# A change to a kernel

A Trainium2 kernel in Tile. Each change is traced through the code before it is run; then its result is given, and at the end why.

## The inputs

From the reference program:

~~~python
kernel_name = 'mk_gnn_resnorm_d1_gnn_r8_db2771'
_drawn_inputs = setup_inputs
def setup_inputs(seed: int=0):
    np.random.seed(seed)
    _w = jnp.asarray
    def _rec_inputs():
        import jax
        import jax.numpy as jnp
        _gk = jax.random.key(seed)
        x = -0.000202 + 1 * jax.random.normal(jax.random.fold_in(_gk, 1), (6250, 128), jnp.float32)
        _s = jax.random.randint(jax.random.fold_in(_gk, 2), (100000,), 0, 6250, jnp.int32)
        _d = jax.random.randint(jax.random.fold_in(_gk, 3), (100000,), 0, 6250, jnp.int32)
        _loop = jnp.arange(6250, dtype=jnp.int32)
        src = jnp.concatenate([_s, _d, _loop])
        dst = jnp.concatenate([_d, _s, _loop])
        _o = jnp.argsort(dst, stable=True)
        src = src[_o]
        dst = dst[_o]
        edge_attr_128 = -6.47781e-05 + 0.999943 * jax.random.normal(jax.random.fold_in(_gk, 11), (206250, 128), jnp.float32)
        return (x, src, dst, edge_attr_128)
    x, src, dst, edge_attr_128 = _rec_inputs()
    def _L0_gnn_setup():
        import jax, jax.numpy as jnp
        import numpy as np
        N_NODES = 6250
        N_EDGES = 200000
        DIM_H = 128
        N_HEADS = 8
        OUT_DIM = DIM_H // N_HEADS
        key = jax.random.key(seed)
        ks = jax.random.split(key, 7)
        scale = 1.0 / np.sqrt(DIM_H)
        return {'h': jax.random.normal(ks[0], (N_NODES, DIM_H), dtype=jnp.float32), 'edge_attr': jax.random.normal(ks[1], (N_EDGES, DIM_H), dtype=jnp.float32), 'WQ': jax.random.normal(ks[2], (DIM_H, DIM_H), dtype=jnp.float32) * scale, 'WK': jax.random.normal(ks[3], (DIM_H, DIM_H), dtype=jnp.float32) * scale, 'WV': jax.random.normal(ks[4], (DIM_H, DIM_H), dtype=jnp.float32) * scale, 'WE': jax.random.normal(ks[5], (DIM_H, DIM_H), dtype=jnp.float32) * scale, 'edge_index': jax.random.randint(ks[6], (2, N_EDGES), 0, N_NODES, dtype=jnp.int64)}
    _L0_gnn_all = _L0_gnn_setup()
    _L0_gnn_in = {k: v for k, v in _L0_gnn_all.items() if k in ('WQ', 'WK', 'WV', 'WE')}
    del _L0_gnn_all
    return {'x': x, 'src': src, 'dst': dst, 'edge_attr_128': edge_attr_128, 'L0_gnn_WQ': _L0_gnn_in['WQ'], 'L0_gnn_WK': _L0_gnn_in['WK'], 'L0_gnn_WV': _L0_gnn_in['WV'], 'L0_gnn_WE': _L0_gnn_in['WE']}
def setup_inputs(seed=0):
    import zlib
    import numpy as np
    out = dict(_drawn_inputs(seed))
    spreads = {}
    factors = {}
    for name, (base, spread) in spreads.items():
        noise = np.random.default_rng([zlib.crc32(name.encode()), seed]).standard_normal(out[name].shape)
        drawn = base * np.exp(spread * noise) if base else spread * noise
        out[name] = jnp.asarray(drawn.astype(out[name].dtype))
    for name, factor in factors.items():
        out[name] = (out[name] * factor).astype(out[name].dtype)
    return out
~~~

## The kernel

This version passes the check below. Parts that the changes do not touch are left out, as marked.

~~~python
from contextlib import ExitStack
import concourse.bass as bass
import concourse.tile as tile
from concourse import mybir
from concourse.bass import ds
from concourse._compat import with_exitstack
F32 = mybir.dt.float32
I32 = mybir.dt.int32
BF16 = mybir.dt.bfloat16
U8 = mybir.dt.uint8
AF = mybir.ActivationFunctionType
ALU = mybir.AluOpType
AX = mybir.AxisListType
P = 128
N, E, D, H, DH = 6250, 206250, 128, 8, 16
NT = (E + P - 1) // P
EPAD = NT * P
B = 4
G = 4
HW = 64
HALF = 16
DRIFT = 24
LEFT, RIGHT = 43, 128
XC = LEFT + N + RIGHT
MW = D + H
CH = 8
GB = 13
XB = 12
LOCK = XB + 6
STEP = 3
GLEAD = 2
OHB = 3
TAIL = 8
NX = 7
LAST = NT - TAIL
QL = N // P
HEAD = 132
NG = (NT + G - 1) // G
AHEAD = 2
EB = 6
SLAG = 2
WT = 8
RC = 16
NJ = (NT + WT - 1) // WT
QW = 42
QP = 3
QROWS = QP * QW
QLOOK = 3
QREG = 16
COL0 = 26
COLP = (11, 5)
COLN = 8
COLV = 6
COLL = 8
RING = 4096
SUMS = 8
XT_AT = RING + P
NB = (N + P - 1) // P
def cut_batches():
    out, t = [], 0
    while t < NT:
        k = B
        if t >= NT - TAIL:
            k = 2 if NT - t > 3 else 1
        out.append(range(t, t + k))
        t += k
    return out
def column_tiles():
    batches = cut_batches()
    at = (COL0 + k * COLP[0] // COLP[1] for k in range(len(batches)))
    return [batches[b][-1] for b in at if b < len(batches) and batches[b][-1] < NT - TAIL - 4 * B]
def pair_of(t):
    return (t // (2 * G), t // G % 2) if t < LAST else (NT, 1)
def pair_start(k):
    return (2 * k * G * N + NT // 2) // NT - DRIFT
def window_start(t):
    k, half = pair_of(t)
    return QL * P + HW if k == NT else pair_start(k) + HALF * half
def q_built(j):
    return min(NB, (j * N // NJ + 3 * P - 1) // P)
@with_exitstack
def edge_attention(ctx: ExitStack, tc: tile.TileContext, x, xT, srcT, srcC, dstT, dstB, dst0, bnd, lo, eaT,
                   wq, wkv, we, out, kv, qtab, qs, relD):
    nc = tc.nc
    cp = ctx.enter_context(tc.tile_pool(name="const", bufs=1))
    xz = cp.tile([P, XC, 2], F32, name="xz")
    xT_sb = xz[:, :, 0]
    C0 = min(NT, HEAD)
    src_sb = [cp.tile([P, C0], I32, name="src0"), cp.tile([P, max(1, NT - C0)], I32, name="src1")]
    nc.sync.dma_start(src_sb[0], srcT[:, :C0])
    wkv_sb = cp.tile([D, 2 * D], F32, name="wkv_sb")
    nc.scalar.dma_start(wkv_sb, wkv)
    wq_sb = cp.tile([D, D], F32, name="wq_sb")
    we_sb = cp.tile([D, D], F32, name="we_sb")
    nc.scalar.dma_start(we_sb, we)
    nc.scalar.dma_start(wq_sb, wq)
    dst_sb = cp.tile([P, NT], I32, name="dst_sb")
    rel = dst_sb.bitcast(F32)
    ones = cp.tile([P, 1], F32, name="ones")
    nc.vector.memset(ones, 1.0)
    iota_f = cp.tile([P, P], F32, name="iota_f")
    shift = cp.tile([P, 3 * P], F32, name="shift")
    ident = cp.tile([P, P], F32, name="ident")
    onehots = [cp.tile([P, 2, B, P], F32, name=f"onehot{i}") for i in range(OHB)]
    cnt_i = cp.tile([1, 1], I32, name="cnt_i")
    batches = cut_batches()
    nbat = len(batches)
    col_batches = [t // B for t in column_tiles()]
    col_half = (len(col_batches) + 1) // 2
    col_at = cp.tile([col_half, 2, P], I32, name="col_at")
    def src_col(t):
        return src_sb[0][:, t:t + 1] if t < C0 else src_sb[1][:, t - C0:t - C0 + 1]
    with ExitStack() as fast:
        ip = fast.enter_context(tc.tile_pool(name="init", bufs=1))
        ep = fast.enter_context(tc.tile_pool(name="edges", bufs=EB))
        cuts = [XC * i // NX for i in range(NX + 1)]
        for i, (a, b) in enumerate(zip(cuts, cuts[1:])):
            st = ep.tile([P, CH * P], F32, name="ea")
            nc.sync.dma_start(st[:, :b - a], xT[:, a:b])
            if i % 2:
                nc.vector.tensor_copy(xT_sb[:, a:b], st[:, :b - a])
            else:
                nc.scalar.copy(xT_sb[:, a:b], st[:, :b - a])
        nc.scalar.dma_start(dst_sb[:, :C0], dstT[:, :C0])
        lo_sb = ip.tile([P, NG], I32, name="lo_sb")
        nc.scalar.dma_start(lo_sb, lo)
        io_i = ip.tile([P, 3 * P], I32, name="io_i")
        nc.gpsimd.iota(io_i, pattern=[[1, 3 * P]], base=-P, channel_multiplier=-1)
        io2 = ip.tile([P, P], I32, name="io2")
        nc.gpsimd.iota(io2, pattern=[[1, P]], base=0, channel_multiplier=0)
        nc.vector.tensor_scalar(shift[:HW], io_i[:HW], 0, None, op0=ALU.is_equal)
        nc.vector.tensor_scalar(shift[HW:], io_i[HW:], HALF - HW, None, op0=ALU.is_equal)
        nc.vector.tensor_scalar(ident, io_i[:, P:2 * P], 0, None, op0=ALU.is_equal)
        for h in range(2):
            for tl in onehots:
                nc.vector.memset(tl[:, h, :, HW - HW * h:P - HW * h], 0.0)
        nc.vector.tensor_copy(iota_f, io2)
        dB_sb = [ip.tile([P, WT * P], I32, name="dB_sb", bufs=1)]
        nc.scalar.dma_start(dB_sb[0][:min(P, NJ)], dstB[:min(P, NJ)])
        bnd_c = ip.tile([P, (NJ + P - 1) // P], I32, name="bnd_c")
        nc.scalar.dma_start(bnd_c, bnd[1:].rearrange("o (g p) -> p (o g)", p=P))
        starts = ip.tile([1, NJ], I32, name="starts")
        nc.scalar.dma_start(starts, dst0)
        bnd_r = ip.tile([1, NJ], I32, name="bnd_r")
        nc.scalar.dma_start(bnd_r, bnd[:1, :NJ])
        nc.vector.tensor_tensor(starts, starts, bnd_r, op=ALU.min)
        nc.vector.tensor_scalar(starts, starts, QP, None, op0=ALU.mult)
        third = ip.tile([P, 1], I32, name="third")
        nc.gpsimd.iota(third, pattern=[[0, 1]], base=0, channel_multiplier=21846)
        nc.vector.tensor_scalar(third, third, 16, None, op0=ALU.arith_shift_right)
        node = ip.tile([P, 1], F32, name="node")
        nc.vector.tensor_copy(node, third)
        cn = ip.tile([P, 16], F32, name="cn")
        nc.vector.memset(cn, 0.0)
        counts = []
        def count(rows, cl, vals, hi):
            nc.vector.tensor_scalar(cl, vals, 0.0, float(hi), op0=ALU.max, op1=ALU.min)
            nc.vector.tensor_tensor(cl, cl, vals, op=ALU.is_equal)
            nc.vector.tensor_reduce(cn[:rows, len(counts):len(counts) + 1], cl, axis=AX.X, op=ALU.add)
            counts.append(rows)
        def from_window(i):
            a, k = i * P, min(P, NJ - i * P)
            if i == len(dB_sb):
                dB_sb.append(ip.tile([P, WT * P], I32, name="dB_sb", bufs=1))
                nc.sync.dma_start(dB_sb[i][:k], dstB[a:a + k])
            d = dB_sb[i]
            w = ip.tile([P, 1], F32, name="wq0", bufs=2)
            nc.vector.tensor_tensor(w[:k], d[:k, :1], bnd_c[:k, i:i + 1], op=ALU.min)
            r = ip.tile([P, WT * P], BF16, name="relq", bufs=1)
            nc.vector.tensor_scalar(r[:k], d[:k], w[:k], None, op0=ALU.subtract)
            nc.sync.dma_start(relD[a:a + k], r[:k])
            cl = ep.tile([P, CH * P], F32, name="ea")
            count(k, cl[:k], r[:k], QW - 1)
        def relative(a, b):
            while a < b:
                g = a // G
                if a % G or b - a < G:
                    e = min(b, (g + 1) * G)
                    nc.vector.tensor_tensor(rel[:, a:e], dst_sb[:, a:e],
                                            lo_sb[:, g:g + 1].to_broadcast([P, e - a]), op=ALU.subtract)
                else:
                    e = b - (b - a) % G
                    k = (e - a) // G
                    nc.vector.tensor_tensor(
                        rel[:, a:e].rearrange("p (g t) -> p g t", t=G),
                        dst_sb[:, a:e].rearrange("p (g t) -> p g t", t=G),
                        lo_sb[:, g:g + k, None].to_broadcast([P, k, G]), op=ALU.subtract)
                a = e
        relative(0, C0)
        def late_loads():
            if NT > C0:
                nc.sync.dma_start(src_sb[1], srcT[:, C0:])
                nc.sync.dma_start(dst_sb[:, C0:], dstT[:, C0:])
        def count_inside():
            W = 4 * 2 * D
            for a in range(0, NT, W):
                e = min(NT, a + W)
                cl = ep.tile([P, CH * P], F32, name="ea")[:, :e - a]
                count(P, cl, rel[:, a:e], HW - 1)
            nc.vector.tensor_reduce(cn[:, :1], cn, axis=AX.X, op=ALU.add)
            pc = psT.tile([1, 1], F32, name="pc", tag="oT")
            nc.tensor.matmul(pc, cn[:, :1], ones, start=True, stop=True)
            nc.vector.tensor_copy(cnt_i, pc)
        gp = fast.enter_context(tc.tile_pool(name="gather", bufs=GB))
        wp = fast.enter_context(tc.tile_pool(name="work", bufs=3))
        sp = fast.enter_context(tc.tile_pool(name="sums", bufs=7))
        psE = fast.enter_context(tc.tile_pool(name="psE", bufs=1, space=bass.MemoryType.PSUM))
        psQ = fast.enter_context(tc.tile_pool(name="psQ", bufs=1, space=bass.MemoryType.PSUM))
        psT = fast.enter_context(tc.tile_pool(name="psT", bufs=2, space=bass.MemoryType.PSUM))
        psA = fast.enter_context(tc.tile_pool(name="psA", bufs=2, space=bass.MemoryType.PSUM))
        psX = fast.enter_context(tc.tile_pool(name="psX", bufs=1, space=bass.MemoryType.PSUM))
        iota_p = psX.tile([P, HW], F32, name="iota_p")
        exp_p = psX.tile([P, B, H], F32, name="exp_p")
        nc.vector.tensor_copy(iota_p, iota_f[:, :HW])
        def pair_bank(i, name, shape):
            pool, tag = ((psE, "eps"), (psT, "oT"), (psQ, "qps"), (psT, "oT"))[i % 4]
            return pool.tile(shape, F32, name=name, tag=tag)
        KB = 4
        def table(b0):
            st = ep.tile([P, CH * P], F32, name="ea").rearrange("p (k f) -> p k f", k=KB)
            blocks = range(b0, min(NB, b0 + KB))
            for b in blocks:
                n = min(P, N - b * P)
                ps = pair_bank(b, "kvacc", [P, 2 * D])
                made = nc.tensor.matmul(ps[:n], xT_sb[:, LEFT + b * P:LEFT + b * P + n], wkv_sb,
                                        start=True, stop=True)
                if b % 2:
                    nc.vector.tensor_copy(st[:n, b - b0, :], ps[:n])
                else:
                    nc.scalar.copy(st[:n, b - b0, :], ps[:n])
            full = [b for b in blocks if (b + 1) * P <= N]
            if full:
                nc.sync.dma_start(
                    kv[b0 * P:(b0 + len(full)) * P].rearrange("(b p) f -> p b f", p=P),
                    st[:, :len(full), :])
            if len(full) < len(blocks):
                b = blocks[-1]
                nc.sync.dma_start(kv[b * P:N], st[:N - b * P, b - b0, :])
            return made
        manual = []
        xbs, stores, norms, pending, ready, finished, loaded_x = {}, [], [], [], [], [], set()
        built, qwork, loaded, regs, rels = [], [], {}, [], {}
        def q_rows(q):
            n = min(P, N - q * P)
            ps = psT.tile([P, D], F32, name="qrows", tag="oT")
            nc.tensor.matmul(ps[:n], xT_sb[:, LEFT + q * P:LEFT + q * P + n], wq_sb, start=True, stop=True)
            yield ps
            st = wp.tile([P, QP, D], BF16, name="qst", bufs=2)
            r1 = wp.tile([P, D], F32, name="qr1", bufs=2)
            yield nc.vector.tensor_copy(st[:n, 0, :], ps[:n])
            yield nc.vector.tensor_tensor(r1[:n], ps[:n], st[:n, 0, :], op=ALU.subtract)
            yield nc.vector.tensor_copy(st[:n, 1, :], r1[:n])
            yield nc.vector.tensor_tensor(st[:n, 2, :], r1[:n], st[:n, 1, :], op=ALU.subtract)
            nc.sync.dma_start(qs[q * P * QP:(q * P + n) * QP].rearrange("(p s) f -> p s f", s=QP), st[:n])
            built.append(q)
        def build_q(until, now):
            while qwork or (now and len(built) < until):
                if not qwork:
                    qwork.append(q_rows(len(built)))
                if next(qwork[0], None) is None:
                    qwork.pop()
                if not now:
                    break
        def load_q(j):
            if j >= NJ or j in loaded:
                return
            if j % QREG == 0:
                regs[:] = nc.values_load_multi_w_load_instructions(
                    starts[0:1, j:min(NJ, j + QREG)], engines=(mybir.EngineType.SP,),
                    min_val=0, max_val=(N - QW) * QP,
                    skip_runtime_bounds_check_because="starts are bounded by bnd")[1]
            loaded[j] = wp.tile([QROWS, D], BF16, name="qw", bufs=QLOOK + 2)
            nc.sync.dma_start(loaded[j], qs[ds(regs[j % QREG], QROWS), :])
        def load_rel(c):
            if c in rels or c * RC >= NT:
                return
            n = min(RC, NT - c * RC) * P
            rels[c] = wp.tile([QROWS, RC * P], BF16, name="relb", bufs=2)
            nc.sync.dma_start(rels[c][:, :n], relD.rearrange("j e -> (j e)")[None, c * RC * P:c * RC * P + n]
                              .to_broadcast([QROWS, n]))
        chunks, aggs, sums, st8, expanded = {}, {}, {}, {}, {}
        ohs, ohTs = {}, {}
        def load_chunk(c):
            if c in chunks or c * CH >= NT:
                return
            n = min(CH, NT - c * CH) * P
            tl = ep.tile([P, CH * P], F32, name="ea")
            nc.sync.dma_start(tl[:, :n], eaT[:, c * CH * P:c * CH * P + n])
            chunks[c] = tl
        def ea_tiles(t, n):
            load_chunk(t // CH)
            j = t % CH * P
            return chunks[t // CH][:, j:j + n * P]
        def lag(b):
            return max(STEP, 12 - (b - LOCK) // 16)
        col_tiles, xz_bytes = {}, xz.rearrange("p n z -> p (n z)").bitcast(U8)
        used = [0]
        copied, projected = [0, 0], []
        runs = P // COLN
        kinds = [range(runs - COLV), range(runs - COLV, runs)]
        ahead = [None, None]
        def addresses(v):
            k, j = divmod(copied[v], len(kinds[v]))
            if k >= len(col_batches):
                return None
            j = kinds[v][j] * COLN
            return nc.values_load_multi_w_load_instructions(
                col_at[k % col_half:k % col_half + 1, k // col_half, j:j + COLN],
                engines=((mybir.EngineType.Activation, mybir.EngineType.DVE)[v],),
                min_val=XT_AT + 8 * LEFT - 4, max_val=XT_AT + 8 * (LEFT + N - 1),
                skip_runtime_bounds_check_because="edges name nodes")[1]
        def columns(b, v, most=runs):
            mine = kinds[v]
            due = int((b - COL0 + COLL) * len(mine) * COLP[1] / COLP[0] + 1e-6)
            while most and copied[v] < min(due, len(col_batches) * len(mine)):
                k, j = divmod(copied[v], len(mine))
                at = ahead[v] or addresses(v)
                copied[v] += 1
                ahead[v] = addresses(v)
                most -= 1
                if k not in col_tiles:
                    col_tiles[k] = wp.tile([P, P], F32, name="xcol", bufs=5)
                to, j = col_tiles[k].bitcast(U8), mine[j] * COLN
                if v:
                    for c in range(0, COLN, 2):
                        nc.vector.tensor_tensor(to[:, 4 * (j + c):4 * (j + c) + 8], xz_bytes[:, ds(at[c] - XT_AT, 8)],
                                                xz_bytes[:, ds(at[c + 1] - XT_AT, 8)], op=ALU.bitwise_or)
                else:
                    for c in range(COLN):
                        nc.scalar.copy(to[:, 4 * (j + c):4 * (j + c) + 4], xz_bytes[:, ds(at[c] - XT_AT, 4)])
        def project_columns(b):
            if b not in col_batches:
                return
            g = gathered[b]
            k = col_batches.index(b)
            pk = psT.tile([P, 2 * D], F32, name="colkv", tag="oT")
            nc.tensor.matmul(pk, col_tiles.pop(k), wkv_sb, start=True, stop=True)
            projected.append((g, pk))
        def place_columns():
            while projected:
                g, pk = projected.pop()
                nc.scalar.copy(g[:, B - 1, :], pk)
        def gather(b, made=None):
            rows, f = (x, D) if b < XB else (kv, 2 * D)
            g = gp.tile([P, B, 2 * D], F32, name="kvrows")
            for i, t in enumerate(batches[b]):
                if b in col_batches and i == B - 1:
                    continue
                k = min(P, (E - t * P + 63) // 64 * 64)
                if k < P:
                    nc.vector.memset(g[k:, i, :], 0.0)
                ins = nc.gpsimd.indirect_dma_start(
                    out=g[:k, i, :f], out_offset=None, in_=rows,
                    in_offset=bass.IndirectOffsetOnAxis(ap=src_col(t)[:k], axis=0))
                if i == 0 and b >= LOCK:
                    made = expanded[b - lag(b)]
                if i == 0 and made is not None:
                    tc.add_manual_dep(ins.ins, made.ins.name,
                                      mybir.DependencyInfo(mybir.DependencyClass.Sync, mybir.DependencyReason.DATA),
                                      reason="gathers keep to TensorE's pace")
            return g
        def project(g, n):
            pt = psT.tile([P, B, P], F32, name="xtps", tag="oT")
            for i in range(n):
                nc.tensor.transpose(pt[:, i, :], g[:, i, :D], ident)
            xgT = wp.tile([P, B, P], F32, name="xgT", tag="kq", bufs=2)
            nc.scalar.copy(xgT[:, :n], pt[:, :n])
            for i in range(0, n, 2):
                k = min(2, n - i)
                pk = pair_bank(i // 2, "kvps", [P, 2, 2 * D])
                for j in range(k):
                    nc.tensor.matmul(pk[:, j, :], xgT[:, i + j, :], wkv_sb, start=True, stop=True)
                nc.scalar.copy(g[:, i:i + k, :], pk[:, :k, :])
        def pairs(b):
            return 2 if b % 2 == 0 and b + 1 < nbat and batches[b + 1][-1] < LAST else 1
        def stage_0(b):
# ... lines 377 to 389 left out
            else:
                nc.vector.tensor_tensor(base, iota_p[:, None, :].to_broadcast([P, n, HW]),
                                        rel[:, t0:t0 + n, None].to_broadcast([P, n, HW]), op=ALU.is_equal)
            for i in range(k):
                ohs[b + i] = oh[:, h + i]
        def stage_0t(b):
            if b in ohTs:
                return
            t0, n, k = batches[b][0], len(batches[b]), pairs(b)
            ohT = wp.tile([QROWS, 2 * B * P], BF16, name="onehotT", bufs=3)
            e0 = t0 % RC * P
            w = n * P if k == 1 else 2 * B * P
            nc.vector.tensor_scalar(ohT[:, :w], rels[t0 // RC][:, e0:e0 + w], node[:QROWS], None,
                                    op0=ALU.is_equal)
            for i in range(k):
                ohTs[b + i] = ohT[:, i * B * P:i * B * P + n * P]
        def stage_a(b, g):
            t0, n = batches[b][0], len(batches[b])
            if b < XB:
                project(g, n)
            ohT = ohTs.pop(b)
            pq = psQ.tile([P, B, D], F32, name="qps")
            for i in range(n):
                expanded[b] = nc.tensor.matmul(pq[:, i, :], ohT[:, i * P:i * P + P], loaded[t0 // WT],
                                               start=True, stop=True)
            pe = psE.tile([P, B, D], F32, name="eps")
            ea = ea_tiles(t0, n)
            for i in range(n):
                nc.tensor.matmul(pe[:, i, :], ea[:, i * P:i * P + P], we_sb, start=True, stop=True)
            st8[b] = [n, g, pq, pe]
        def stage_b(b):
            n, g, pq, pe = st8[b]
            t0 = wp.tile([P, B, D], F32, name="kq", bufs=2)
            nc.vector.tensor_tensor(t0[:, :n], g[:, :n, :D], pq[:, :n], op=ALU.mult)
            yield
            t1 = wp.tile([P, B, D], F32, name="kqe", bufs=2)
            nc.vector.tensor_tensor(t1[:, :n], t0[:, :n], pe[:, :n], op=ALU.mult)
            yield
            sc = wp.tile([P, B, H], F32, name="sc")
            nc.vector.tensor_reduce(sc[:, :n], t1[:, :n].rearrange("p b (h d) -> p b h d", h=H),
                                    axis=AX.X, op=ALU.add)
            yield
            nc.vector.tensor_scalar(sc[:, :n], sc[:, :n], -20.0, 20.0, op0=ALU.max, op1=ALU.min)
            st8[b] = [n, g, sc]
        def weigh(b):
            n, g, sc = st8[b]
            nc.scalar.activation(exp_p[:, :n], sc[:, :n], AF.Exp, scale=0.25)
            m = wp.tile([P, B, MW], F32, name="msg")
            nc.scalar.activation(m[:, :n, D:], sc[:, :n], AF.Exp, scale=0.25)
            st8[b] = [n, g, m]
        def windows(q):
            return [(k, pair_start(k) - q * P) for k in range(min(NT, LAST + 2 * G - 1) // (2 * G))
                    if -HW - HALF < pair_start(k) - q * P < P]
        def add_windows(ps, q, first, stop):
            parts = windows(q)
            for i, (k, s) in enumerate(parts):
                nc.tensor.matmul(ps, shift[:, P - s:2 * P - s], sums[k // 2][:, k % 2],
                                 start=first and i == 0, stop=stop and i == len(parts) - 1)
        fins = {}
        def finish(q):
            ps = psT.tile([P, MW], F32, name="finps", tag="oT")
            add_windows(ps, q, True, True)
            if q % 2 == 0:
                fins[q] = sp.tile([P, 2, MW], F32, name="fin", bufs=2)
            fin = fins[q - q % 2]
            nc.scalar.copy(fin[:, q % 2], ps)
            if q % 2:
                q -= 1
                pending.append(layernorm(nc, sp, fins.pop(q), xbs.pop(q), out, q, 2, stores))
        def messages(b):
            n, g, m = st8[b]
            nc.vector.tensor_tensor(
                m[:, :n, :D].rearrange("p b (h d) -> p b h d", h=H),
                g[:, :n, D:].rearrange("p b (h d) -> p b h d", h=H),
                exp_p[:, :n, :, None].to_broadcast([P, n, H, DH]), op=ALU.mult)
        def stage_c(b):
            (n, g, m), oh = st8.pop(b), ohs.pop(b)
            for i in range(n):
                t = batches[b][i]
                k, half = pair_of(t)
                q = t * N // NT // P
                if q % 2 == 0 and q < NB and q not in loaded_x:
                    loaded_x.add(q)
                    xbs[q] = load_x(nc, sp, x, q, min(2, NB - q))
                final = k == NT
                u = k if final else k // 2
                first = u not in aggs
                if first:
                    aggs[u] = psA.tile([P, 2, MW], F32, name="agg")
# ... lines 479 to 481 left out
                nc.tensor.matmul(aggs[u][:, 0 if final else k % 2], oh[:, i, :], m[:, i, :],
                                 start=not final and t % (2 * G) == 0, stop=tail)
                if tail and final:
                    norms.extend(pending)
                    pending.clear()
                    while norms:
                        fill()
                    norms.append(layernorm(nc, sp, aggs.pop(u)[:, :1], xbs.pop(QL), out, QL, 1, stores))
                elif tail and (k % 2 == 1 or t == LAST - 1):
                    sums[u] = sp.tile([P, 2, MW], F32, name="sum", bufs=SUMS)
                    nc.scalar.copy(sums[u][:, :k % 2 + 1], aggs.pop(u)[:, :k % 2 + 1])
                    while len(finished) < QL and all(v // 2 <= u for v, _ in windows(len(finished))):
                        ready.append(len(finished))
                        finished.append(u)
        gathered = {b: gather(b) for b in range(2)}
        for b0 in range(0, NB, KB):
            made = table(b0)
            if b0 < 4 * KB:
                a = XC * b0 // (4 * KB)
                nc.vector.memset(xz[:, a:XC * (b0 + KB) // (4 * KB), 1], 0.0)
            if b0 == 2 * KB:
                load_chunk(0)
            for b in range(len(gathered), min(XB, nbat)):
                if (b - 2 if b < 5 else b) * KB > b0:
                    break
                gathered[b] = gather(b, made=made)
        assert len(gathered) == min(XB, nbat)
        from_window(0)
        build_q(q_built(QLOOK + 2), True)
        nc.sync.dma_start(col_at, srcC.rearrange("(h p) e -> p h e", h=2))
        nc.vector.tensor_scalar(col_at, col_at, 8, XT_AT + 8 * LEFT, op0=ALU.mult, op1=ALU.add)
        odd = col_at[:, :, (runs - COLV) * COLN:].rearrange("k h (c z) -> k h c z", z=2)[:, :, :, 1]
        nc.vector.tensor_scalar(odd, odd, 4, None, op0=ALU.subtract)
        load_rel(0)
        for j in range(QLOOK):
            load_q(j)
        def fill():
            if qwork:
                build_q(0, False)
            elif norms and next(norms[0], None) is None:
                norms.pop(0)
        held = []
        for b in range(nbat + 3):
            if b >= XB and not manual:
                manual.append(fast.enter_context(tc.manual_schedule()))
            held += [(b + SLAG, store) for store in stores]
            stores.clear()
            if held and (held[0][0] <= b or b >= nbat):
                held.pop(0)[1]()
            if b < nbat:
                load_chunk(batches[b][0] // CH + EB - 3)
                load_rel(batches[b][0] // RC + 1)
                load_q(batches[b][0] // WT + QLOOK)
                g = gathered.pop(b)
                if b == min(XB, nbat - 1):
                    late_loads()
                if b == min(XB + 8, nbat - 1):
                    relative(C0, NT)
                if b == 14:
                    from_window(1)
                if b == 0:
                    stage_0t(0)
                stage_a(b, g)
                if b + GLEAD < nbat and b + GLEAD not in gathered:
                    gathered[b + GLEAD] = gather(b + GLEAD)
            norms.extend(pending)
            pending.clear()
            for _ in range(len(ready) if b >= nbat - 2 else 1):
                if ready:
                    finish(ready.pop(0))
            steps = stage_b(b - 1) if 0 <= b - 1 < nbat else iter(())
            next(steps, None)
            if b < nbat:
                stage_0(b)
            fill()
            next(steps, None)
            if b + 1 < nbat:
                stage_0t(b + 1)
            if b < nbat:
                columns(b, 1, 1)
            fill()
            next(steps, None)
            if b < nbat:
                columns(b, 1, 1)
            if 0 <= b - 2 < nbat:
                messages(b - 2)
            if b < nbat:
                columns(b, 1)
            fill()
            next(steps, None)
# ... lines 572 to 599 left out
def any_order(ctx, tc, x, xT_sb, srcT, dstT, eaT, wq_sb, we_sb, iota_f, out, kv, qtab):
    nc = tc.nc
    ap = ctx.enter_context(tc.tile_pool(name="any", bufs=1))
    lp = ctx.enter_context(tc.tile_pool(name="anyl", bufs=2))
    ps1 = ctx.enter_context(tc.tile_pool(name="anyps", bufs=2, space=bass.MemoryType.PSUM))
    for b in range(NB):
        n = min(P, N - b * P)
        ps = ps1.tile([P, D], F32, name="qtps")
        nc.tensor.matmul(ps[:n], xT_sb[:, LEFT + b * P:LEFT + b * P + n], wq_sb, start=True, stop=True)
        st = lp.tile([P, D], F32, name="qts")
        nc.scalar.copy(st[:n], ps[:n])
        nc.sync.dma_start(qtab[b * P:b * P + n], st[:n])
    acc = ap.tile([P, NB, MW], F32, name="acc")
    nc.vector.memset(acc, 0.0)
    with tc.For_i(0, NT, 1) as t:
        ea = lp.tile([P, P], F32, name="aea")
        nc.sync.dma_start(ea, eaT[:, ds(t * P, P)])
        si = lp.tile([P, 1], I32, name="asi")
        nc.sync.dma_start(si, srcT[:, ds(t, 1)])
        di = lp.tile([P, 1], I32, name="adi")
        nc.sync.dma_start(di, dstT[:, ds(t, 1)])
        df = lp.tile([P, 1], F32, name="adf")
        nc.vector.tensor_copy(df, di)
        qi = lp.tile([P, 1], I32, name="aqi")
        nc.vector.tensor_scalar(qi, df, 0.0, None, op0=ALU.max)
        g = lp.tile([P, 2 * D], F32, name="ag")
        nc.gpsimd.indirect_dma_start(out=g[:], out_offset=None, in_=kv,
                                     in_offset=bass.IndirectOffsetOnAxis(ap=si[:, 0:1], axis=0))
        gq = lp.tile([P, D], F32, name="agq")
        nc.gpsimd.indirect_dma_start(out=gq[:], out_offset=None, in_=qtab,
                                     in_offset=bass.IndirectOffsetOnAxis(ap=qi[:, 0:1], axis=0))
        pe = ps1.tile([P, D], F32, name="aeps")
        nc.tensor.matmul(pe, ea, we_sb, start=True, stop=True)
        nc.vector.tensor_tensor(gq, gq, g[:, :D], op=ALU.mult)
        nc.vector.tensor_tensor(gq, gq, pe, op=ALU.mult)
        sc = lp.tile([P, H], F32, name="asc")
        nc.vector.tensor_reduce(sc, gq.rearrange("p (h d) -> p h d", h=H), axis=AX.X, op=ALU.add)
        nc.vector.tensor_scalar(sc, sc, -20.0, 20.0, op0=ALU.max, op1=ALU.min)
        m = lp.tile([P, MW], F32, name="amsg")
# ... lines 639 to 642 left out
        dq = lp.tile([P, NB], F32, name="adq")
        nc.vector.tensor_scalar(dq, iota_f[:, :NB], -float(P), df, op0=ALU.mult, op1=ALU.add)
        oh = lp.tile([P, NB, P], F32, name="aoh", bufs=1)
        nc.vector.tensor_tensor(oh, iota_f[:, None, :].to_broadcast([P, NB, P]),
                                dq[:, :, None].to_broadcast([P, NB, P]), op=ALU.is_equal)
        for b0 in range(0, NB, 3):
            k = min(3, NB - b0)
            pa = ps1.tile([P, 3, MW], F32, name="aagg")
# ... lines 651 to 658 left out
def load_x(nc, sp, x, q, k):
    n = min(P, N - q * P)
    xb = sp.tile([P, k, D], F32, name="xb", bufs=2)
    nc.sync.dma_start(xb[:n], x[q * P:q * P + (k - 1) * P + n].rearrange("(b p) f -> p b f", p=n))
    return xb
def layernorm(nc, sp, agg, xb, out, q, k, stores):
    n = min(P, N - q * P)
    def new(name, *w):
        return sp.tile([P, k, *w], F32, name=name, bufs=2)
    rz, h, st, mv, v, y, vh, w = (new(*a) for a in (
        ("rz", H), ("h", D), ("st", 6), ("mv", 2), ("v", 1), ("y", 1), ("vh", 1), ("w", 1)))
# ... lines 670 to 692 left out
def kernel(x, src, dst, edge_attr_128, L0_gnn_WQ, L0_gnn_WK, L0_gnn_WV, L0_gnn_WE):
# ... lines 694 to 697 left out
    src, dst, ea = np.asarray(src), np.asarray(dst), np.asarray(edge_attr_128)
# ... lines 699 to 702 left out
    dstT = np.full(EPAD, -1, dst.dtype)
# ... lines 704 to 725 left out
    args = {k: nc.dram_tensor(k, a.shape, mybir.dt.from_np(a.dtype), kind="ExternalInput").ap()
            for k, a in arrays.items()}
    args["out"] = nc.dram_tensor("out", (N, D), F32, kind="ExternalOutput").ap()
    args["kv"] = nc.dram_tensor("kv", (N, 2 * D), F32, kind="Internal").ap()
    args["qs"] = nc.dram_tensor("qs", (N * QP, D), BF16, kind="Internal").ap()
    args["relD"] = nc.dram_tensor("relD", (NJ, WT * P), BF16, kind="Internal").ap()
    args["qtab"] = nc.dram_tensor("qtab", (N, D), F32, kind="Internal").ap()
# ... lines 733 to 737 left out
~~~

## The check

Each version is built for the chip and then run in the instruction-level simulator with its race detector on. The run must end, and the outputs must be finite and agree with the reference within bounds. A version can fail by a data race, a semaphore race, a deadlock, NaN or inf, wrong values, a read of memory that it has not written, or a refusal by the build. The simulator fills memory that was never written with NaN and refuses most reads of bytes that still belong to an earlier tile. Tile gives a tile its slot at its first write; tiles of one tag take their slots in the order in which the code first writes them, while other ready work may be reordered; a deadlock over slots is found when the kernel is built.

## Change 1, to the kernel above

~~~diff
--- before.py
+++ after.py
@@ -20,8 +20,8 @@
 HW = 64
 HALF = 16
 DRIFT = 24
-LEFT, RIGHT = 43, 128
-XC = LEFT + N + RIGHT
+LEFT = 1
+XC = LEFT + N + 1
 MW = D + H
 CH = 8
 GB = 13
@@ -37,10 +37,10 @@
 HEAD = 132
 NG = (NT + G - 1) // G
 AHEAD = 2
-EB = 6
+EB = 5
 SLAG = 2
 WT = 8
-RC = 16
+RC = 8
 NJ = (NT + WT - 1) // WT
 QW = 42
 QP = 3
@@ -48,9 +48,10 @@
 QLOOK = 3
 QREG = 16
 COL0 = 26
-COLP = (11, 5)
-COLN = 8
-COLV = 6
+COLP = (11, 6)
+COLN = 9
+COL3 = 12
+COLV = 5
 COLL = 8
 RING = 4096
 SUMS = 8
@@ -83,7 +84,7 @@
                    wq, wkv, we, out, kv, qtab, qs, relD):
     nc = tc.nc
     cp = ctx.enter_context(tc.tile_pool(name="const", bufs=1))
-    xz = cp.tile([P, XC, 2], F32, name="xz")
+    xz = cp.tile([P, XC, 3], F32, name="xz")
     xT_sb = xz[:, :, 0]
     C0 = min(NT, HEAD)
     src_sb = [cp.tile([P, C0], I32, name="src0"), cp.tile([P, max(1, NT - C0)], I32, name="src1")]
@@ -94,8 +95,7 @@
     we_sb = cp.tile([D, D], F32, name="we_sb")
     nc.scalar.dma_start(we_sb, we)
     nc.scalar.dma_start(wq_sb, wq)
-    dst_sb = cp.tile([P, NT], I32, name="dst_sb")
-    rel = dst_sb.bitcast(F32)
+    rel = cp.tile([P, NT], BF16, name="rel")
     ones = cp.tile([P, 1], F32, name="ones")
     nc.vector.memset(ones, 1.0)
     iota_f = cp.tile([P, P], F32, name="iota_f")
@@ -121,12 +121,14 @@
                 nc.vector.tensor_copy(xT_sb[:, a:b], st[:, :b - a])
             else:
                 nc.scalar.copy(xT_sb[:, a:b], st[:, :b - a])
-        nc.scalar.dma_start(dst_sb[:, :C0], dstT[:, :C0])
         lo_sb = ip.tile([P, NG], I32, name="lo_sb")
         nc.scalar.dma_start(lo_sb, lo)
-        io_i = ip.tile([P, 3 * P], I32, name="io_i")
+        gp = fast.enter_context(tc.tile_pool(name="gather", bufs=GB))
+        io = gp.tile([P, B, 2 * D], F32, name="kvrows").rearrange("p b f -> p (b f)").bitcast(I32)
+        io_i, io2 = io[:, :3 * P], io[:, 3 * P:4 * P]
+        dst_sb, bnd_r = io[:, 4 * P:4 * P + C0], io[:1, 4 * P + C0:4 * P + C0 + NJ]
+        nc.scalar.dma_start(dst_sb, dstT[:, :C0])
         nc.gpsimd.iota(io_i, pattern=[[1, 3 * P]], base=-P, channel_multiplier=-1)
-        io2 = ip.tile([P, P], I32, name="io2")
         nc.gpsimd.iota(io2, pattern=[[1, P]], base=0, channel_multiplier=0)
         nc.vector.tensor_scalar(shift[:HW], io_i[:HW], 0, None, op0=ALU.is_equal)
         nc.vector.tensor_scalar(shift[HW:], io_i[HW:], HALF - HW, None, op0=ALU.is_equal)
@@ -135,13 +137,12 @@
             for tl in onehots:
                 nc.vector.memset(tl[:, h, :, HW - HW * h:P - HW * h], 0.0)
         nc.vector.tensor_copy(iota_f, io2)
-        dB_sb = [ip.tile([P, WT * P], I32, name="dB_sb", bufs=1)]
+        dB_sb = [ep.tile([P, CH * P], F32, name="ea").bitcast(I32)]
         nc.scalar.dma_start(dB_sb[0][:min(P, NJ)], dstB[:min(P, NJ)])
         bnd_c = ip.tile([P, (NJ + P - 1) // P], I32, name="bnd_c")
         nc.scalar.dma_start(bnd_c, bnd[1:].rearrange("o (g p) -> p (o g)", p=P))
         starts = ip.tile([1, NJ], I32, name="starts")
         nc.scalar.dma_start(starts, dst0)
-        bnd_r = ip.tile([1, NJ], I32, name="bnd_r")
         nc.scalar.dma_start(bnd_r, bnd[:1, :NJ])
         nc.vector.tensor_tensor(starts, starts, bnd_r, op=ALU.min)
         nc.vector.tensor_scalar(starts, starts, QP, None, op0=ALU.mult)
@@ -161,36 +162,41 @@
         def from_window(i):
             a, k = i * P, min(P, NJ - i * P)
             if i == len(dB_sb):
-                dB_sb.append(ip.tile([P, WT * P], I32, name="dB_sb", bufs=1))
+                dB_sb.append(ep.tile([P, CH * P], F32, name="ea").bitcast(I32))
                 nc.sync.dma_start(dB_sb[i][:k], dstB[a:a + k])
             d = dB_sb[i]
             w = ip.tile([P, 1], F32, name="wq0", bufs=2)
             nc.vector.tensor_tensor(w[:k], d[:k, :1], bnd_c[:k, i:i + 1], op=ALU.min)
-            r = ip.tile([P, WT * P], BF16, name="relq", bufs=1)
+            r = ep.tile([P, CH * P], F32, name="ea").bitcast(BF16)[:, :WT * P]
             nc.vector.tensor_scalar(r[:k], d[:k], w[:k], None, op0=ALU.subtract)
             nc.sync.dma_start(relD[a:a + k], r[:k])
             cl = ep.tile([P, CH * P], F32, name="ea")
             count(k, cl[:k], r[:k], QW - 1)
-        def relative(a, b):
+        def relative(a, b, dst_sb):
+            off = a
             while a < b:
                 g = a // G
                 if a % G or b - a < G:
                     e = min(b, (g + 1) * G)
-                    nc.vector.tensor_tensor(rel[:, a:e], dst_sb[:, a:e],
+                    nc.vector.tensor_tensor(rel[:, a:e], dst_sb[:, a - off:e - off],
                                             lo_sb[:, g:g + 1].to_broadcast([P, e - a]), op=ALU.subtract)
                 else:
                     e = b - (b - a) % G
                     k = (e - a) // G
                     nc.vector.tensor_tensor(
                         rel[:, a:e].rearrange("p (g t) -> p g t", t=G),
-                        dst_sb[:, a:e].rearrange("p (g t) -> p g t", t=G),
+                        dst_sb[:, a - off:e - off].rearrange("p (g t) -> p g t", t=G),
                         lo_sb[:, g:g + k, None].to_broadcast([P, k, G]), op=ALU.subtract)
                 a = e
-        relative(0, C0)
+        relative(0, C0, dst_sb)
+        late = []
         def late_loads():
             if NT > C0:
                 nc.sync.dma_start(src_sb[1], srcT[:, C0:])
-                nc.sync.dma_start(dst_sb[:, C0:], dstT[:, C0:])
+                for a in range(C0, NT, CH * P):
+                    st, e = ep.tile([P, CH * P], F32, name="ea").bitcast(I32), min(NT, a + CH * P)
+                    nc.sync.dma_start(st[:, :e - a], dstT[:, a:e])
+                    late.append((a, e, st))
         def count_inside():
             W = 4 * 2 * D
             for a in range(0, NT, W):
@@ -201,7 +207,6 @@
             pc = psT.tile([1, 1], F32, name="pc", tag="oT")
             nc.tensor.matmul(pc, cn[:, :1], ones, start=True, stop=True)
             nc.vector.tensor_copy(cnt_i, pc)
-        gp = fast.enter_context(tc.tile_pool(name="gather", bufs=GB))
         wp = fast.enter_context(tc.tile_pool(name="work", bufs=3))
         sp = fast.enter_context(tc.tile_pool(name="sums", bufs=7))
         psE = fast.enter_context(tc.tile_pool(name="psE", bufs=1, space=bass.MemoryType.PSUM))
@@ -275,7 +280,7 @@
             if c in rels or c * RC >= NT:
                 return
             n = min(RC, NT - c * RC) * P
-            rels[c] = wp.tile([QROWS, RC * P], BF16, name="relb", bufs=2)
+            rels[c] = wp.tile([QROWS, RC * P], BF16, name="relb", bufs=3)
             nc.sync.dma_start(rels[c][:, :n], relD.rearrange("j e -> (j e)")[None, c * RC * P:c * RC * P + n]
                               .to_broadcast([QROWS, n]))
         chunks, aggs, sums, st8, expanded = {}, {}, {}, {}, {}
@@ -296,20 +301,29 @@
         col_tiles, xz_bytes = {}, xz.rearrange("p n z -> p (n z)").bitcast(U8)
         used = [0]
         copied, projected = [0, 0], []
-        runs = P // COLN
-        kinds = [range(runs - COLV), range(runs - COLV, runs)]
+        mid = P - COL3 * COLV
+        few = -(-mid // COLN)
+        cut = [mid * i // few for i in range(few + 1)] + [mid + COL3 * (i + 1) for i in range(COLV)]
+        pieces = list(zip(cut, cut[1:]))
+        kinds = [pieces[:few], pieces[few:]]
         ahead = [None, None]
         def addresses(v):
             k, j = divmod(copied[v], len(kinds[v]))
             if k >= len(col_batches):
                 return None
-            j = kinds[v][j] * COLN
+            i, j = kinds[v][j]
             return nc.values_load_multi_w_load_instructions(
-                col_at[k % col_half:k % col_half + 1, k // col_half, j:j + COLN],
+                col_at[k % col_half:k % col_half + 1, k // col_half, i:j],
                 engines=((mybir.EngineType.Activation, mybir.EngineType.DVE)[v],),
-                min_val=XT_AT + 8 * LEFT - 4, max_val=XT_AT + 8 * (LEFT + N - 1),
+                min_val=XT_AT + 12 * LEFT - 4, max_val=XT_AT + 12 * (LEFT + N - 1),
                 skip_runtime_bounds_check_because="edges name nodes")[1]
-        def columns(b, v, most=runs):
+        mixed = []
+        def part():
+            while mixed:
+                by = col_tiles[mixed.pop()].bitcast(I32)[:, mid:].rearrange("p (c z) -> p c z", z=3)
+                nc.vector.tensor_tensor(by[:, :, :2], by[:, :, :2],
+                                        by[:, :, 2:].to_broadcast([P, (P - mid) // 3, 2]), op=ALU.bitwise_xor)
+        def columns(b, v, most=P):
             mine = kinds[v]
             due = int((b - COL0 + COLL) * len(mine) * COLP[1] / COLP[0] + 1e-6)
             while most and copied[v] < min(due, len(col_batches) * len(mine)):
@@ -319,20 +333,27 @@
                 ahead[v] = addresses(v)
                 most -= 1
                 if k not in col_tiles:
-                    col_tiles[k] = wp.tile([P, P], F32, name="xcol", bufs=5)
-                to, j = col_tiles[k].bitcast(U8), mine[j] * COLN
+                    col_tiles[k] = wp.tile([P, P], F32, name="xcol", bufs=6)
+                to, (i, e) = col_tiles[k], mine[j]
                 if v:
-                    for c in range(0, COLN, 2):
-                        nc.vector.tensor_tensor(to[:, 4 * (j + c):4 * (j + c) + 8], xz_bytes[:, ds(at[c] - XT_AT, 8)],
-                                                xz_bytes[:, ds(at[c + 1] - XT_AT, 8)], op=ALU.bitwise_or)
+                    part()
+                    for c in range(0, e - i, 3):
+                        one, two, all3 = (xz_bytes[:, ds(a - XT_AT, n)].bitcast(I32)
+                                          for a, n in zip(at[c:c + 3], (12, 12, 4)))
+                        nc.vector.scalar_tensor_tensor(to.bitcast(I32)[:, i + c:i + c + 3], one, all3, two,
+                                                       op0=ALU.bitwise_xor, op1=ALU.bitwise_xor)
+                    if j + 1 == len(mine):
+                        mixed.append(k)
                 else:
-                    for c in range(COLN):
-                        nc.scalar.copy(to[:, 4 * (j + c):4 * (j + c) + 4], xz_bytes[:, ds(at[c] - XT_AT, 4)])
+                    for c in range(e - i):
+                        nc.scalar.copy(to.bitcast(U8)[:, 4 * (i + c):4 * (i + c) + 4], xz_bytes[:, ds(at[c] - XT_AT, 4)])
         def project_columns(b):
             if b not in col_batches:
                 return
             g = gathered[b]
             k = col_batches.index(b)
+            if k in mixed:
+                part()
             pk = psT.tile([P, 2 * D], F32, name="colkv", tag="oT")
             nc.tensor.matmul(pk, col_tiles.pop(k), wkv_sb, start=True, stop=True)
             projected.append((g, pk))
@@ -422,11 +443,10 @@
             t0 = wp.tile([P, B, D], F32, name="kq", bufs=2)
             nc.vector.tensor_tensor(t0[:, :n], g[:, :n, :D], pq[:, :n], op=ALU.mult)
             yield
-            t1 = wp.tile([P, B, D], F32, name="kqe", bufs=2)
-            nc.vector.tensor_tensor(t1[:, :n], t0[:, :n], pe[:, :n], op=ALU.mult)
+            nc.vector.tensor_tensor(t0[:, :n], t0[:, :n], pe[:, :n], op=ALU.mult)
             yield
             sc = wp.tile([P, B, H], F32, name="sc")
-            nc.vector.tensor_reduce(sc[:, :n], t1[:, :n].rearrange("p b (h d) -> p b h d", h=H),
+            nc.vector.tensor_reduce(sc[:, :n], t0[:, :n].rearrange("p b (h d) -> p b h d", h=H),
                                     axis=AX.X, op=ALU.add)
             yield
             nc.vector.tensor_scalar(sc[:, :n], sc[:, :n], -20.0, 20.0, op0=ALU.max, op1=ALU.min)
@@ -498,7 +518,7 @@
             made = table(b0)
             if b0 < 4 * KB:
                 a = XC * b0 // (4 * KB)
-                nc.vector.memset(xz[:, a:XC * (b0 + KB) // (4 * KB), 1], 0.0)
+                nc.vector.memset(xz[:, a:XC * (b0 + KB) // (4 * KB), 1:], 0.0)
             if b0 == 2 * KB:
                 load_chunk(0)
             for b in range(len(gathered), min(XB, nbat)):
@@ -509,10 +529,11 @@
         from_window(0)
         build_q(q_built(QLOOK + 2), True)
         nc.sync.dma_start(col_at, srcC.rearrange("(h p) e -> p h e", h=2))
-        nc.vector.tensor_scalar(col_at, col_at, 8, XT_AT + 8 * LEFT, op0=ALU.mult, op1=ALU.add)
-        odd = col_at[:, :, (runs - COLV) * COLN:].rearrange("k h (c z) -> k h c z", z=2)[:, :, :, 1]
+        nc.vector.tensor_scalar(col_at, col_at, 12, XT_AT + 12 * LEFT, op0=ALU.mult, op1=ALU.add)
+        odd = col_at[:, :, mid:].rearrange("k h (c z) -> k h c z", z=3)[:, :, :, 1]
         nc.vector.tensor_scalar(odd, odd, 4, None, op0=ALU.subtract)
         load_rel(0)
+        load_rel(1)
         for j in range(QLOOK):
             load_q(j)
         def fill():
@@ -530,13 +551,13 @@
                 held.pop(0)[1]()
             if b < nbat:
                 load_chunk(batches[b][0] // CH + EB - 3)
-                load_rel(batches[b][0] // RC + 1)
+                load_rel(batches[b][0] // RC + 2)
                 load_q(batches[b][0] // WT + QLOOK)
                 g = gathered.pop(b)
                 if b == min(XB, nbat - 1):
                     late_loads()
-                if b == min(XB + 8, nbat - 1):
-                    relative(C0, NT)
+                if late and b >= min(XB + 2, nbat - 1):
+                    relative(*late.pop(0))
                 if b == 14:
                     from_window(1)
                 if b == 0:
~~~

### Trace

1. Hunks in order.
- LEFT = 1, XC = 6252; EB 5, RC 8; COLP (11, 6), COLN 9, COL3 12, COLV 5.
- xz becomes [P, XC, 3] F32; rel becomes its own BF16 tile.
- Pool "gather" opens earlier; io_i, io2, dst_sb and bnd_r become views of one "kvrows" tile.
- dB_sb, r and the late dst staging move to tag "ea".
- relative takes its source with an offset; relb gets bufs=3.
- Column pieces are recut; DVE uses a three-way xor and part(); xcol gets bufs=6.
- "kqe" goes, t0 is multiplied in place.
- The memset covers planes 1 and 2; col_at is scaled by 12; load_rel(1) is added, lookahead is +2; relative runs per late piece.

2. Constants. NT = 1612, C0 = 132, NJ = 202, NB = 49. The xT cuts are 6252/7, about 893 wide, inside the 1024 of "ea". The host code that builds xT is left out. io holds 1024 words; bnd_r ends at 512 + 132 + 202 = 846, inside.

3. Space, per partition. xz goes from 6421·8 = 51368 to 6252·12 = 75024 bytes, +23656. Savings:
- rel against dst_sb: 3224
- io_i and io2: 2048
- dB_sb: 4096
- bnd_r: 808
- relq: 2048
- one "ea" slot: 4096
- relb, 8192 to 6144: 2048
- kqe: 4096

These sum to 22464, and xcol adds 512. Net growth is about 1704 bytes, which is small; the total cannot be formed.

4. Does io starve "kvrows"? io takes one of 13 slots and gathers 0 to 11 take 12. The readers of io (shift, ident, iota_f, starts, relative(0, C0)) depend on no gather, so io releases before gather(12) needs a slot.

5. "ea" slots in the prologue, 5 slots. Seven staging tiles rotate, each freed by a copy. dB_sb[0] then holds one slot until `tensor_scalar(r[:k], d[:k], ...)` in from_window(0). Chunk 0 holds one from b0 = 8. The table tiles rotate in the other three, each freed by its kv store. In from_window(0) the live set is dB0, chunk 0 and r, then chunk 0, r and cl: three at a time. No cycle here.

6. "ea" slots in the loop. A batch has 4 tiles and a chunk 8, so batch b reads chunk b//2 and `load_chunk(... + EB - 3)` loads b//2 + 2. `manual_schedule` is entered at b = 12.
- b = 12: chunk 8 is loaded; chunks 6, 7 and 8 are live, and chunk 5 was last read in stage_a(11). late_loads makes pieces (132, 1156) and (1156, 1612): late0 and late1. Five live tiles, five slots.
- b = 13: chunk 8 is already in `chunks`; stage_a(13) is the last reader of chunk 6.
- b = 14: load_chunk(9) needs chunk 6 freed, which follows stage_a(13). `relative(*late.pop(0))` reads late0 and frees it. Live: 7, 8, 9, late1.

7. from_window(1), still at b = 14, with k = 74.
- dB_sb[1] takes the one free slot, late0's. Live: 7, 8, 9, late1, dB1, which is five.
- `r` needs a sixth slot at its first write, `tensor_scalar(r[:k], d[:k], w[:k], ...)`. That instruction reads d, so dB1 cannot give up its slot first.
- late1 is freed by relative at b = 15, a VectorE instruction written after the r write.
- Chunk 7 is last read by the `pe` matmuls of stage_a(15). psE has bufs=1, so pe(15) needs pe(14) freed by stage_b(14)'s second multiply, on VectorE, written in trip 15. stage_a(15) also needs ohT from stage_0t; `pairs(14)` = 2, so that was built at trip 13, which removes that one dependence but not the pe one.
- Chunks 8 and 9 are freed later still.

So every slot that r could take is freed only by VectorE work written after the r write.

8. Can that work run ahead of the r write? The Trainium skill, page "PSUM — Partial Sum Buffer", states that the VectorE queue is strict FIFO, so the order is fixed when the queue is built. Tile may reorder ready work other than first writes of one tag. relative(late1) writes only rel and would be ready early. Hoisting it above the r write would free a slot; r takes it, dB1 frees, and cl takes that. Against this, trips 14 and 15 lie inside `tc.manual_schedule()`. The code inside it interleaves stages by hand with `next(steps, None)` and `fill()`, which suggests that written order is kept. In written order the r write heads the VectorE queue waiting for a slot whose release stands behind it.

9. Slot count before the change, for comparison of the arithmetic. Four live chunks (lookahead 3) plus cl made five of six slots, with d and r in "init". Now the demand at the r write is three chunks, late1, dB1 and r: six against EB = 5.

10. Late rel timing. Columns 132 onward are first read by stage_0 at b = 32 or 33, after the writes at b = 14 and 15. Both piece starts are multiples of G. BF16 holds 0 to 63 exactly, and larger values never round into that range. The head of stage_0 is left out.

11. relb with RC = 8. Batch b uses rels[b//2] and loads b//2 + 2. A pair from even b has e0 = 0 and w = 1024, which fits. At b = 2, rels[3] needs rels[0], last read by stage_0t(0), so three slots serve. relD rows from 128 are read from c = 128, long after from_window(1).

12. Three-way xor. mid = 68, few = 8, and the DVE pieces are 12 wide. `one` = (x1, 0, 0). `two` starts 4 bytes early: (0, x2, 0), where the first word is plane 2 of the previous column, zeroed by the memset over 0 to XC. With all3 = x3 the result is (x1^x3, x2^x3, x3). part() xors word 2 into words 0 and 1, which restores x1 and x2. Node 6249 reads up to byte 12·6251 = 75012, inside 75024. All operands start at partition 0. The pointer scalar sits at a register offset; the Trainium skill does not say whether that form is accepted, so a refusal stays possible. The call of project_columns is left out.

13. The in-place t0 multiply is elementwise over the same range, and the reduce reads t0 afterwards through a tracked dependency. t0 shares "kq" with xgT; each frees after readers written before the next-but-one allocation.

14. Weighing. The "ea" count in step 7 exceeds the slots on the written order, and a slot deadlock is found at build. It is escaped only if VectorE work written after the r write, such as relative(late1), is hoisted ahead of it inside the manual region. A refusal over the register-addressed scalar or over space is possible but not shown by the printed lines. The forecast is a deadlock at the first write of r in from_window(1).

Verdict before the run: it deadlocks (chance of passing: 18 in 100).

### Result

The version deadlocked.

~~~text
DeadlockException: Deadlock detected!
Tile qps_1255 (needed by I-1256, InstMatmult from kernel.py::434) is waiting for a slot of tag 'qps' (without tag= or offset=, a tile's tag is its name) of pool 'psQ' (bufs=1); all of that tag's slots are held by qps_1194.
Tile kvrows_2465 (needed by I-2468, InstDMACopy from kernel.py::373) is waiting for a slot of tag 'kvrows' (without tag= or offset=, a tile's tag is its name) of pool 'gather' (bufs=13); all of that tag's slots are held by kvrows_1060, kvrows_1114, kvrows_1166, kvrows_1204, kvrows_1265, kvrows_1320, kvrows_1365, kvrows_1403, kvrows_1450, kvrows_1491, kvrows_1743, kvrows_1974, kvrows_2245.
Tile ea_1248 (needed by I-1249, InstTensorScalarPtr from kernel.py::171) is waiting for a slot of tag 'ea' (without tag= or offset=, a tile's tag is its name) of pool 'edges' (bufs=5); all of that tag's slots are held by ea_1029, ea_1145, ea_1154, ea_1237, ea_1244.
If the tiles on a line above must be live at the same time, raise bufs= for their tag or give some of them another tag.
  line 754, in kernel: with tile.TileContext(nc) as tc:
~~~

## Trying a fix

Step 7 found it: `ea_1248` is r in `from_window(1)` at b = 14; the five holders are chunks 7, 8, 9, late1 and dB1. `qps_1255` and `kvrows_2465` wait behind it. Calling `from_window(1)` after trip 15's `relative` removes late1 without another slot.

~~~diff
--- before.py
+++ after.py
@@ -559,5 +559,5 @@
                 if late and b >= min(XB + 2, nbat - 1):
                     relative(*late.pop(0))
-                if b == 14:
+                if b == 16:
                     from_window(1)
                 if b == 0:
~~~

At b = 16 both late pieces are consumed and chunk 7 was last read in trip 15. Chunks 8, 9 and 10, dB1 and r fill five slots; cl takes dB1's after r is written. The relD rows are first loaded in trip 252, so the delay is harmless. No space is added. The register-addressed xor and the left-out tail remain risks that the deadlock may have hidden, so a pass is likely, not certain. Chance of passing: 77 in 100.

The patched version passed the check.

The pass confirms that the "ea" slot count at `r` was the fault and that trip 16 leaves enough slots; the patched version was not run on a chip. The one changed line cures the fault without an added slot or wait and keeps all of the change. It gives up only the earlier place of `from_window(1)`, two trips back. The register-addressed xor passed with it, but no run tested that hunk alone.

## Why change 1 failed

The rule comes from the check and the message: a tile needs a free slot at its first write, and a holder that the blocked instruction itself reads, or whose last reader stands behind it, cannot supply one. Before the change `d` and `r` lay in pool "init" and the late columns were loaded straight into `dst_sb`, so the loop's demand on "ea" stayed within six slots. The patched count stays within five slots because both late pieces are consumed first.

On a chip. The build stops while the instructions are being ordered, so no program exists and nothing reaches a chip.

On a chip. The build stops while the instructions are being ordered, so no program exists and nothing reaches a chip.

The trace in hindsight. Steps 6 and 7 decided it, and they hold. The result settles step 8's doubt: `relative` on the second late piece was not moved ahead of the write of `r`. That step had guessed at what `tc.manual_schedule()` does.

The patched version keeps the xor with its register-addressed scalar and the same tile sizes, and it passes, so the refusals left open in steps 3, 12 and 14 do not arise. Steps 2, 10 and 12 rested partly on left-out lines: the host layout of xT, the head of stage_0 and the call of project_columns.

To carry over. When scratch tiles move onto a shared tag, or its bufs shrinks, count the live tiles of that tag at each first write, trip by trip. Where the holders fill every slot, check that some holder's last reader can run before that write and is not the writing instruction itself. A last reader that is written earlier can still be held up by work behind that write, and one that is written later on the same engine helps only if it is moved ahead, which did not happen here.
